# A change to a kernel

A Trainium2 kernel in Tile for eight cores. Each change is traced through the code before it is run; then its result is given, and at the end why.

## The inputs

From the reference program:

~~~python
kernel_name = 'mk_flamingo_gated_d2_seqx_r8_c36bc8'
~~~

The reference program's inputs, by name, type and shape, before any split over the cores:

~~~text
x: bfloat16 [8, 56, 128]
ctx_1024: bfloat16 [8, 1500, 128]
g_xattn: bfloat16 [2]
g_ffn: bfloat16 [2]
L0_xattn_Wq: bfloat16 [128, 128]
L0_xattn_bq: bfloat16 [128]
L0_xattn_Wk: bfloat16 [128, 128]
L0_xattn_bk: bfloat16 [128]
L0_xattn_Wv: bfloat16 [128, 128]
L0_xattn_bv: bfloat16 [128]
L0_xattn_Wo: bfloat16 [128, 128]
L0_xattn_bo: bfloat16 [128]
L0_ffn_Wr: bfloat16 [128, 8]
L0_ffn_W1: bfloat16 [8, 128, 512]
L0_ffn_b1: bfloat16 [8, 512]
L0_ffn_W2: bfloat16 [8, 512, 128]
L0_ffn_b2: bfloat16 [8, 128]
L1_xattn_Wk: bfloat16 [128, 128]
L1_xattn_Wv: bfloat16 [128, 128]
L1_xattn_bv: bfloat16 [128]
L1_xattn_Wq: bfloat16 [128, 128]
L1_xattn_bq: bfloat16 [128]
L1_xattn_Wo: bfloat16 [128, 128]
L1_xattn_bo: bfloat16 [128]
L1_ffn_w1: bfloat16 [512, 128]
L1_ffn_conv_w: bfloat16 [512, 1, 3]
L1_ffn_conv_b: bfloat16 [512]
L1_ffn_w2: bfloat16 [128, 512]
~~~

## The kernel

This version passes the check below. Parts that the changes do not touch are left out, as marked.

~~~python
import numpy as np
import ml_dtypes
import concourse.bass as bass
import concourse.tile as tile
from concourse import mybir
F32 = mybir.dt.float32
BF = mybir.dt.bfloat16
F16 = mybir.dt.float16
ALU = mybir.AluOpType
ACT = mybir.ActivationFunctionType
AX = mybir.AxisListType
S = 56
D = 128
H = 16
E = 8
NT = 12
KT = 125
NK = 1500
EPS = 1e-5
MAGIC = 12582912.0
LNEXP = "natural_log_exp_and_others"
def input_shard_spec():
    b = ("core_a", "core_b", "hbm")
    return {"x": (b, None, None), "ctx_1024": (b, None, None)}
def kernel(tc, ins, outs):
    nc = tc.nc
    V, A, G, T = nc.vector, nc.scalar, nc.gpsimd, nc.tensor
    out = outs[0]
    p = np.arange(128)
    cb = np.zeros((128, 128 + 448), np.float32)
    cb[:, 0:128] = np.arange(128)[None, :]
    diag = np.full((128, E, S), 99.0, np.float32)
    for t in range(S):
        diag[t, :, t] = np.arange(E)
    cb[:, 128:] = diag.reshape(128, -1)
    const_b = nc.inline_tensor(cb.astype(ml_dtypes.bfloat16), "const_b")
    with (
        tc.sbuf_pool(name="w", bufs=1) as wp,
        tc.sbuf_pool(name="s", bufs=1) as sp,
# ... lines 40 to 49 stand in the diff
        psc = psc_cm.__enter__()
        sched = tc.manual_schedule()
        sched.__enter__()
        x_sb = W("x_sb", [S, D])
        ctx = W("ctx", [KT, NT, D])
        ctx_d = ins["ctx_1024"][0].rearrange("(p t) d -> p t d", t=NT)
        wq, wk, wv, wo = (W("w" + n, [D, D]) for n in "qkvo")
        cB = W("cB", [128, 576])
        dma = nc.sync.dma_start
        dma(out=x_sb[:], in_=ins["x"][0])
        dma(out=ctx[:, 0:2, :], in_=ctx_d[:, 0:2, :])
        dma(out=wk[:], in_=ins["L0_xattn_Wk"][:, :])
        dma(out=wq[:], in_=ins["L0_xattn_Wq"][:, :])
        dma(out=ctx[:, 2:6, :], in_=ctx_d[:, 2:6, :])
        dma(out=wv[:], in_=ins["L0_xattn_Wv"][:, :])
        dma(out=ctx[:, 6:12, :], in_=ctx_d[:, 6:12, :])
        dma(out=wo[:], in_=ins["L0_xattn_Wo"][:, :])
        wr = W("wr", [D, E])
        dma(out=wr[:], in_=ins["L0_ffn_Wr"][:, :])
        lwk, lwv, lwq, lwo = (W("l" + n, [D, D]) for n in ("wk", "wv", "wq", "wo"))
        f1 = W("f1", [128, 4, D])
        f2 = W("f2", [D, 512])
        cw = W("cw", [128, 4, 3])
        dma(out=f1[:], in_=ins["L1_ffn_w1"].rearrange("(p c) d -> p c d", c=4))
        dma(out=f2[:], in_=ins["L1_ffn_w2"][:, :])
        dma(out=cw[:], in_=ins["L1_ffn_conv_w"].rearrange("(p c) o k -> p c (o k)", c=4))
        for t_, k_ in ((lwk, "Wk"), (lwq, "Wq"), (lwo, "Wo"), (lwv, "Wv")):
            dma(out=t_[:], in_=ins["L1_xattn_" + k_][:, :])
        dma(out=cB[:], in_=const_b[:, :])
        w1 = W("w1", [D, E, 512])
        w2 = W("w2", [128, E, 4, D])
        w1d = ins["L0_ffn_W1"].rearrange("e d f -> d e f")
        w2d = ins["L0_ffn_W2"].rearrange("e (p c) d -> p e c d", c=4)
        for i in range(4):
            dma(out=w1[:, 2 * i:2 * i + 2], in_=w1d[:, 2 * i:2 * i + 2])
        for i in range(4):
            dma(out=w2[:, 2 * i:2 * i + 2], in_=w2d[:, 2 * i:2 * i + 2])
        row_list = [
            ("bq", "L0_xattn_bq", 128), ("gx", "g_xattn", 2), ("gf", "g_ffn", 2), ("bv", "L0_xattn_bv", 128),
            ("bo", "L0_xattn_bo", 128), ("bv1", "L1_xattn_bv", 128), ("bq1", "L1_xattn_bq", 128),
            ("bo1", "L1_xattn_bo", 128), ("cvb", "L1_ffn_conv_b", 512),
        ]
        rows = W("rows", [1, sum(n for _, _, n in row_list)])
        ro = {}
        off = 0
        for nm_, key, n in row_list:
            ro[nm_] = (off, n, key)
            off += n
        def row(nm_):
            o, n, _ = ro[nm_]
            return rows[0:1, o:o + n]
        def load_row(nm_, eng=G):
            eng.dma_start(out=row(nm_), in_=ins[ro[nm_][2]][:].unsqueeze(0))
        ones_b = W("ones_b", [128, 128])
        V.memset(ones_b[:], 1.0)
        zero_b = W("zero_b", [128, 128])
        V.memset(zero_b[:], 0.0)
        bank = pacc.tile([128, 512], F32, name="bank")
        def warm(*ns):
            jk = mps("junk", [128, 512])
            for n in ns:
                T.matmul(jk[:, 0:n], zero_b[:], ones_b[:, 0:1].to_broadcast([128, n]), start=True, stop=True)
        warm(*([256] * 10))
        epsc = W("epsc", [128, 1], F32)
        V.memset(epsc[:], EPS)
        ctxT = W("ctxT", [D, 1504])
        V.memset(ctxT[:, NK:1504], 0.0)
        kT = W("kT", [D, 1504])
        V.memset(kT[:, NK:1504], 0.0)
        vvX = W("vvX", [KT, NT, 576])
        onX = W("onX", [KT, 576])
        V.memset(vvX[:, 0:4], 0.0)
        V.memset(onX[:], 0.0)
        V.memset(onX[:].rearrange("p (i x) -> p i x", x=144)[:, :, 0:128]
                 .rearrange("p i (j y) -> p i j y", y=32)[:, :, :, 0:8], 1.0)
        idb_t = W("idb", [128, 128])
        G.affine_select(out=idb_t[:], in_=ones_b[:], pattern=[[-1, 128]], compare_op=ALU.is_equal,
                        fill=0.0, base=0, channel_multiplier=1)
        idb = idb_t[:]
        load_row("bq")
        hm0 = W("hm0", [128, H])
        G.affine_select(out=hm0[:], in_=ones_b[:, 0:H], pattern=[[-8, H]],
                        compare_op=ALU.is_ge, fill=0.0, base=0, channel_multiplier=1)
        hm1 = W("hm1", [128, H])
        G.affine_select(out=hm1[:], in_=hm0[:], pattern=[[8, H]],
                        compare_op=ALU.is_ge, fill=0.0, base=7, channel_multiplier=-1)
        hmask = W("hmask", [128, 8, S])
        for hh in range(2):
            G.tensor_copy(hmask[64 * hh:64 * hh + 64],
                          hm1[64 * hh:64 * hh + 64, 8 * hh:8 * hh + 8].unsqueeze(2).to_broadcast([64, 8, S]))
        for nm_ in ("gx", "gf", "bv", "bo", "bq1"):
            load_row(nm_)
        G.memset(vvX[:, 4:6].bitcast(F32), 0.0)
        G.memset(vvX[:, 6:12].bitcast(F32), 0.0)
        for nm_ in ("bv1", "bo1", "cvb"):
            load_row(nm_)
        idf_t = W("idf", [128, 128], F32)
        G.tensor_copy(idf_t[:], idb)
        idf = idf_t[:]
        ones_f = W("ones_f", [128, 128], F32)
        G.memset(ones_f[:], 1.0)
        b1 = W("b1", [128, 512])
        b2 = W("b2", [128, D])
        G.memset(b1[:], 0.0)
        G.memset(b2[:], 0.0)
        G.dma_start(out=b1[0:E, :], in_=ins["L0_ffn_b1"][:, :])
        G.dma_start(out=b2[0:E, :], in_=ins["L0_ffn_b2"][:, :])
        cmat = W("cmat", [128, 128])
        G.tensor_scalar(cmat[:], idb, -1.0 / D, None, ALU.add)
        oh = W("oh", [S, 128])
        G.memset(oh[:], 0.0)
        ohs = W("ohs", [S, 128])
        G.memset(ohs[:], 0.0)
        idh = W("idh", [S, S], F16)
        G.tensor_copy(idh[:], idb[0:S, 0:S])
        xqT = W("xqT", [D, 58], BF)
        G.memset(xqT[:], 0.0)
        xc3 = W("xc3", [S, 129], F32)
        G.memset(xc3[:, 128:129], float(1e-5 * np.sqrt(EPS)))
        am2 = W("am2", [S, 3], F32)
        G.memset(am2[:, 2:3], 1e-5)
        m15 = W("m15", [128, 1], F32)
        G.memset(m15[:], -1536.0)
        cvb = W("cvb_r", [1, 4, 128])
        G.tensor_copy(cvb[:], row("cvb").rearrange("o (p c) -> o c p", c=4))
        A.preload_act_table_set(LNEXP)
        def rstd(name, src, scale):
            l = st(name + "_ln", [S, 1])
            A.activation(l[:], src, ACT.Ln, bias=epsc[0:S], scale=scale)
            r = st(name + "_r", [S, 1])
            A.activation(r[:], l[:], ACT.Exp, scale=-0.5)
            return r
        def stats(name, ap):
            b6 = st(name + "_b6", [S, 6])
            V.bn_stats(b6[:], ap)
            mv = st(name + "_mv", [S, 2])
            V.bn_aggr(mv[:], b6[:])
            return mv
        CK = [(0, 2), (2, 4), (6, 4), (10, 2)]
        def ctx_t(c):
            t0, n = CK[c]
            cps = mps("ctxT_ps", [128, 4, 128], BF)
            for j in range(n):
                T.transpose(cps[:, j, 0:KT], ctx[:, t0 + j, :], idb[0:KT, 0:KT])
            return cps
        def ctx_ev(c, cps, cp):
            t0, n = CK[c]
            cp(ctxT[:, KT * t0:KT * (t0 + n)].rearrange("p (j k) -> p j k", j=n), cps[:, 0:n, 0:KT])
        def k_proj(c):
            t0, n = CK[c]
            kps = mps("k_ps", [128, 500])
            T.matmul(kps[:, 0:KT * n], wk[:], ctxT[:, KT * t0:KT * (t0 + n)], start=True, stop=True)
            return kps
        def k_ev(c, kps, cp):
            t0, n = CK[c]
            cp(kT[:, KT * t0:KT * (t0 + n)], kps[:, 0:KT * n])
        def v_proj(c):
            t0, n = CK[c]
            vps = mps("v_ps", [128, 4, 128])
            for j in range(n):
                t = t0 + j
                T.matmul(vps[:, j, :], ctxT[:, KT * t:KT * t + 128], wv[:], start=True, stop=True)
            for j in range(n):
                dst = (vvX[:, t0 + j, :].rearrange("p (i x) -> p i x", x=144)[:, :, 0:128]
                       .rearrange("p i (j y) -> p i j y", y=32)[:, :, :, 0:8])
                V.tensor_copy(dst, vps[0:KT, j, :].rearrange("p (j i y) -> p i j y", j=4, i=4))
        mv = stats("l1", x_sb[:])
        r0 = rstd("l1", mv[:, 1:2], 1.0)
        cps = ctx_t(0)
        ctx_ev(0, cps, A.copy)
        warm(256, 256, 128)
        xh = st("xh", [S, D], BF)
        V.tensor_scalar_sub(xh[:], x_sb[:], mv[:, 0:1])
        Dr0 = st("Dr0", [S, S], BF)
        V.tensor_scalar_mul(Dr0[:], idb[0:S, 0:S], r0[:])
        xhT_ps = mps("xhT_ps", [128, S])
        T.matmul(xhT_ps[:], xh[:], Dr0[:], start=True, stop=True)
        kps = k_proj(0)
        k_ev(0, kps, A.copy)
        xhT = st("xhT", [D, S], BF)
        V.tensor_copy(xhT[:], xhT_ps[:])
        qT_ps = mps("qT_ps", [128, S])
        T.matmul(qT_ps[:], row("bq"), ones_b[0:1, 0:S], start=True, stop=False)
        T.matmul(qT_ps[:], wq[:], xhT[:], start=False, stop=True)
        qblk = st("qblk", [D, 8, S], BF)
        V.tensor_tensor(qblk[:], qT_ps[:].unsqueeze(1).to_broadcast([D, 8, S]), hmask[:], op=ALU.mult)
        cps = ctx_t(1)
        ctx_ev(1, cps, A.copy)
        sc_t = {}
        pT_t = {}
        acc = bank[:, 0:2 * S].rearrange("p (w s) -> p w s", w=2)
        SC0 = float(1.0 / np.sqrt(8.0))
        def scores(t):
            sc = psc.tile([128, 2, 512], F32, name="sc", tag="sc")
            n = KT if t == 1 else 128
            for hh in range(2):
                T.matmul(sc[0:n, hh, 0:448], kT[64 * hh:64 * hh + 64, KT * t:KT * t + n], qblk[64 * hh:64 * hh + 64],
                         start=True, stop=True, tile_position=(64 * hh, 0))
            sc_t[t] = sc
        def expo(t, split=False):
            pT = wp.tile([KT, H * S], BF, name="pT", tag="pT", bufs=5)
            if split:
                for hh in range(2):
                    A.activation(pT[:, 448 * hh:448 * hh + 448], sc_t[t][0:KT, hh, 0:448], ACT.Exp, scale=SC0)
            else:
                A.activation(pT[:].rearrange("p (a b) -> p a b", a=2), sc_t[t][0:KT, :, 0:448], ACT.Exp, scale=SC0)
            pT_t[t] = pT
        def pv(t):
            pT = pT_t[t]
            for w in range(2):
                for i in range(4):
                    for j in range(4):
                        lw = (vvX[:, t, :] if w == 0 else onX[:])[:, 136 * i + 32 * j:136 * i + 32 * j + 32]
                        h = 4 * j + i
                        T.matmul(acc[32 * j:32 * j + 32, w], lw, pT[:, S * h:S * h + S],
                                 start=(t == 0 and w == 0 and i == 0), stop=(t == NT - 1 and i == 3),
                                 tile_position=(0, 32 * j), skip_group_check=True)
# ... lines 267 to 275 left out
        def pair(n):
# ... lines 277 to 279 left out
            pv(2 * n)
            pv(2 * n + 1)
# ... lines 282 to 290 left out
        pair(1)
        kps = k_proj(3)
        k_ev(3, kps, V.tensor_copy)
        v_proj(2)
        asum = W("asum", [128, 2], F32)
        V.tensor_reduce(asum[:, 0:1], f1[:].rearrange("p c d -> p (c d)"), AX.X, ALU.add, apply_absolute_value=True)
        pair(2)
        v_proj(3)
        tg_ps = mps("tg_ps", [128, 4])
        o = ro["gx"][0]
        T.matmul(tg_ps[:], ones_b[0:1, :], rows[0:1, o:o + 4], start=True, stop=True)
        tg = W("tg", [128, 4], F32)
        A.activation(tg[:], tg_ps[:], ACT.Exp, scale=2.0)
        V.tensor_reduce(asum[:, 1:2], f2[:], AX.X, ALU.add, apply_absolute_value=True)
        V.tensor_scalar_add(tg[:], tg[:], 1.0)
        V.reciprocal(tg[:], tg[:])
        V.tensor_scalar(tg[:], tg[:], -2.0, 1.0, ALU.mult, ALU.add)
        bc2_ps = mps("bc2_ps", [128, 2])
        for i, n_ in enumerate(("bv", "bq1")):
            T.matmul(bc2_ps[:, i:i + 1], row(n_), ones_b[0:1, 0:1], start=True, stop=True)
        pair(3)
        am_ps = mps("am_ps", [128, 2])
        T.matmul(am_ps[:], ones_f[:], asum[:], start=True, stop=True)
        bc2 = W("bc2", [128, 2])
        V.tensor_copy(bc2[:], bc2_ps[:])
        bvb = W("bvb", [128, 2, S])
        V.tensor_copy(bvb[:, 0, :], bc2[:, 0:1].to_broadcast([128, S]))
        am = W("am", [128, 2], F32)
        V.tensor_scalar(am[:], am_ps[:], 1.0 / 65536.0, 1e-5, ALU.mult, ALU.max)
        c0_ps = mps("c0_ps", [S, 128])
        T.matmul(c0_ps[:], bvb[:, 0, :], wo[:], start=True, stop=False)
        T.matmul(c0_ps[:], ones_b[0:1, 0:S], row("bo"), start=False, stop=True)
        wrs_ps = mps("wrs_ps", [128, E])
        T.matmul(wrs_ps[:], ones_b[:], wr[:], start=True, stop=True)
        ws = W("ws", [128, 2], F32)
        V.reciprocal(ws[:], am[:])
        woX = W("woX", [D, 256])
        G.tensor_copy(woX[:, 0:128], wo[:])
        wst = W("wst", [D, 6], F32)
        V.bn_stats(wst[:], wo[:])
        wst2 = W("wst2", [D, 2], F32)
        V.bn_aggr(wst2[:], wst[:])
        def ternary(name, src, k):
            a = W(name + "_a", [128, 512])
            b = W(name + "_b", [128, 512])
            V.tensor_scalar(a[:], src, ws[:, k:k + 1], 0.5, ALU.mult, ALU.is_gt)
            V.tensor_scalar(b[:], src, ws[:, k:k + 1], -0.5, ALU.mult, ALU.is_lt)
            t_ = W(name + "_t", [128, 512])
            V.tensor_tensor(t_[:], a[:], b[:], op=ALU.subtract)
            return t_
        t1 = ternary("t1", f1[:].rearrange("p c d -> p (c d)"), 0)
        cwf = W("cwf", [128, 4, 3], F32)
        V.tensor_scalar(cwf[:], cw[:], am[:, 0:1], 1.0 / 127.0, ALU.mult, ALU.mult)
        V.tensor_scalar_sub(woX[:, 128:256], wo[:], wst2[:, 0:1])
        tks = []
        for k in range(3):
            tk = W("tk%d" % k, [128, 4, D])
            G.tensor_tensor(tk[:], t1[:].rearrange("p (c d) -> p c d", c=4),
                            cwf[:, :, k:k + 1].to_broadcast([128, 4, D]), op=ALU.mult)
            tks.append(tk)
        pair(4)
        xr = W("xr", [S, 2, D], F32)
        V.scalar_tensor_tensor(xr[:, 0, :], c0_ps[:], tg[0:S, 0:1], x_sb[:], ALU.mult, ALU.add)
        xmv = stats("xr", xr[:, 0, :])
        wrc = W("wrc", [D, E], F32)
        V.scalar_tensor_tensor(wrc[:], wrs_ps[:], -1.0 / D, wr[:], ALU.mult, ALU.add)
        V.tensor_scalar_sub(xr[:, 1, :], xr[:, 0, :], xmv[:, 0:1])
        xrT_ps = mps("xrT_ps", [128, S])
        T.transpose(xrT_ps[:], xr[:, 0, :], idf[0:S, 0:S])
        xrT = W("xrT", [D, S], F32)
        bqk_ps = mps("bqk_ps", [128, 1])
        T.matmul(bqk_ps[:], lwk[:], bc2[:, 1:2], start=True, stop=True)
        V.tensor_copy(xrT[:], xrT_ps[:])
        bqk = W("bqk", [D, S])
        V.tensor_copy(bqk[:], bqk_ps[:].to_broadcast([D, S]))
        fsc = W("fsc", [128, 1], F32)
        V.tensor_scalar_mul(fsc[:], am[:, 1:2], tg[:, 3:4])
        pair(5)
        psc_cm.__exit__(None, None, None)
        pt_cm = tc.psum_pool(name="pt", bufs=4, reuse_waits="tile")
# ... lines 371 to 612 stand in the diff
        with tc.collective(replica_groups=[list(range(8))], shared_outs=[every[:]], sems=1) as cc:
            (recv,) = cc.sems
            cc.remote_dma_broadcast_einops(every[:], xo[:], remote_sem=recv, repeat="R p f -> S p R f")
            cc.wait_inc(recv, 16, acquire=[every[:]])
        nc.sync.dma_start(out=out.rearrange("b s d -> s b d"), in_=every[:])
~~~

## The check

Each version is built for the chip and then run in the instruction-level simulator with its race detector on. The run must end, and the outputs must be finite and agree with the reference within bounds. A version can fail by a data race, a semaphore race, a deadlock, NaN or inf, wrong values, a read of memory that it has not written, or a refusal by the build. The simulator fills memory that was never written with NaN and refuses most reads of bytes that still belong to an earlier tile. Tile gives a tile its slot at its first write; tiles of one tag take their slots in the order in which the code first writes them, while other ready work may be reordered; a deadlock over slots is found when the kernel is built. The race detector takes semaphore waits and drains, with what follows from them, as order. Queue order serves between TensorE's matmuls and transposes, except in the row-tile case below; on another engine it does not order a compute instruction's write after an earlier compute instruction's read, whatever the distance. It also counts as data races, when nothing orders them, two engines on one PSUM bank and 32-partition quadrant, reads included; two matmuls from different row tiles of one tiling mode into one bank and quadrant; and two Pool instructions in which different Q7 cores both read or both write the same 16 partitions, the cores being counted from each operand's start partition. A wait on an engine's compute instruction covers its earlier compute instructions. Most reads of SBUF or PSUM bytes last written under another tensor's name are refused, padding included.

## Change 1, to the kernel above

~~~diff
--- before.py
+++ after.py
@@ -40,10 +40,14 @@
         tc.psum_pool(name="pacc", bufs=1) as pacc,
         tc.psum_pool(name="pm", bufs=3) as pm,
     ):
+        kept = {}
+        sfx = [""]
         def W(name, shape, dt=BF):
-            return wp.tile(shape, dt, name=name)
+            if name not in kept:
+                kept[name] = wp.tile(shape, dt, name=name)
+            return kept[name]
         def st(name, shape, dt=F32):
-            return sp.tile(shape, dt, name=name)
+            return sp.tile(shape, dt, name=name + sfx[0])
         def mps(name, shape, dt=F32):
             return pm.tile(shape, dt, name=name, tag="m")
         psc_cm = tc.psum_pool(name="psc", bufs=2)
@@ -371,242 +375,324 @@
         pt = pt_cm.__enter__()
         def tps(name, shape):
             return pt.tile(shape, F32, name=name, tag="t")
-        rec = st("rec", [128, S])
-        V.reciprocal(rec[:], acc[:, 1, :])
-        nm = st("nm", [128, S], BF)
-        V.tensor_tensor(nm[:], acc[:, 0, :], rec[:], op=ALU.mult)
-        M_ps = mps("M_ps", [128, 128])
-        T.matmul(M_ps[:], lwq[:], lwk[:], start=True, stop=True)
-        Mb = W("Mb", [D, D])
-        A.copy(Mb[:], M_ps[:])
-        woT_ps = mps("woT_ps", [128, 128], BF)
-        T.transpose(woT_ps[:], lwo[:], idb)
-        lwoT = W("lwoT", [D, D])
-        A.copy(lwoT[:], woT_ps[:])
-        w1k = W("w1k", [D, 3, 4, 128])
-        def w1k_build(k):
-            wps = mps("w1k_ps", [128, 4, 128], BF)
+        tot = W("tot", [1, 1], mybir.dt.int32)
+        xo = W("xo", [S, D])
+        def neg_max_row(name, mx3, n):
+            mx = st(name + "_m", [n, 1], BF)
+            V.tensor_reduce(mx[:], mx3[:], AX.X, ALU.max)
+            r_ps = bank[0:1, 384:384 + n]
+            T.matmul(r_ps, mx[:], idb[0:n, 0:n], start=True, stop=True)
+            r = st(name, [1, n], BF)
+            V.tensor_scalar_mul(r[:], r_ps, -1.0)
+            return r[:]
+        def tail(safe):
+            rec = st("rec", [128, S])
+            V.reciprocal(rec[:], acc[:, 1, :])
+            if not safe:
+                cl0 = st("cl0", [128, S])
+                G.tensor_scalar(cl0[:], rec[:], 1e-25, 1e25, ALU.max, ALU.min)
+                ok0 = st("ok0", [128, S], BF)
+                G.tensor_tensor(ok0[:], cl0[:], rec[:], op=ALU.is_equal)
+            nm = st("nm", [128, S], BF)
+            V.tensor_tensor(nm[:], acc[:, 0, :], rec[:], op=ALU.mult)
+            if not safe:
+                M_ps = mps("M_ps", [128, 128])
+                T.matmul(M_ps[:], lwq[:], lwk[:], start=True, stop=True)
+                Mb = W("Mb", [D, D])
+                A.copy(Mb[:], M_ps[:])
+                woT_ps = mps("woT_ps", [128, 128], BF)
+                T.transpose(woT_ps[:], lwo[:], idb)
+                lwoT = W("lwoT", [D, D])
+                A.copy(lwoT[:], woT_ps[:])
+            w1k = W("w1k", [D, 3, 4, 128])
+            def w1k_build(k):
+                wps = mps("w1k_ps", [128, 4, 128], BF)
+                for c in range(4):
+                    T.transpose(wps[:, c, :], tks[k][:, c, :], idb)
+                V.tensor_copy(w1k[:, k], wps[:])
+            if not safe:
+                w1k_build(0)
+            x1T_ps = tps("x1T_ps", [128, S])
+            T.matmul(x1T_ps[:], woX[:, 0:128], nm[:], start=True, stop=True)
+            x1_ps = tps("x1_ps", [S, 128])
+            T.matmul(x1_ps[:], nm[:], woX[:, 128:256], start=True, stop=True)
+            x1T = st("x1T", [D, S])
+            V.scalar_tensor_tensor(x1T[:], x1T_ps[:], tg[:, 0:1], xrT[:], ALU.mult, ALU.add)
+            xc1 = st("xc1", [S, D], BF)
+            V.scalar_tensor_tensor(xc1[:], x1_ps[:], tg[0:S, 0:1], xr[:, 1, :], ALU.mult, ALU.add)
+            rl_ps = tps("rl_ps", [S, E])
+            T.matmul(rl_ps[:], x1T[:], wrc[:], start=True, stop=True)
+            sq = st("sq", [S, D])
+            ss1 = st("ss1", [S, 1])
+            A.activation(sq[:], xc1[:], ACT.Square, accum_out=ss1[:])
+            r1 = rstd("l2", ss1[:], 1.0 / D)
+            m8 = st("m8", [S, 8])
+            V.max(m8[:], rl_ps[:])
+            ix = st("ix", [S, 8], mybir.dt.uint32)
+            V.max_index(ix[:], m8[:], rl_ps[:])
+            z0 = st("z0", [S, E])
+            V.tensor_scalar_sub(z0[:], rl_ps[:], m8[:, 0:1])
+            ixf = st("ixf", [S, 1])
+            V.tensor_copy(ixf[:], ix[:, 0:1])
+            ex = st("ex", [S, E])
+            esum = st("esum", [S, 1])
+            A.activation(ex[:], z0[:], ACT.Exp, scale=r1[:], accum_out=esum[:])
+            A.preload_act_table(ACT.Gelu)
+            G.tensor_scalar(oh[:, 0:E], cB[0:S, 0:E], ixf[:], None, ALU.is_equal)
+            if not safe:
+                w1k_build(1)
+                w1k_build(2)
+                bv1_ps = mps("bv1_ps", [128, 1])
+                T.matmul(bv1_ps[:], row("bv1"), ones_b[0:1, 0:1], start=True, stop=True)
+                N_ps = mps("N_ps", [128, 128])
+                T.matmul(N_ps[:], lwv[:], lwoT[:], start=True, stop=True)
+            bv1c = W("bv1c", [128, 1])
+            B1 = st("B1", [S, E, S], BF)
+            xm_ps = [tps("xm_ps%d" % g, [128, 4, S]) for g in range(2)]
+            xm = st("xm", [D, E, S], BF)
+            for g in range(2):
+                V.tensor_scalar(B1[:, 4 * g:4 * g + 4].rearrange("p e t -> p (e t)"), cB[0:S, 128 + 224 * g:352 + 224 * g],
+                                ixf[:], r1[:], ALU.is_equal, ALU.mult)
+                T.matmul(xm_ps[g][:], xc1[:], B1[:, 4 * g:4 * g + 4], start=True, stop=True)
+            oT_ps = [tps("oT_ps%d" % g, [128, S]) for g in range(1)]
+            T.matmul(oT_ps[0][:], oh[:], idb[0:S, 0:S], start=True, stop=True)
+            if not safe:
+                V.tensor_copy(bv1c[:], bv1_ps[:])
+            sr = st("sr", [S, 1])
+            V.reciprocal(sr[:], esum[:])
+            V.tensor_scalar_mul(sr[:], sr[:], tg[0:S, 2:3])
+            G.tensor_scalar(ohs[:, 0:E], oh[:, 0:E], sr[:], None, ALU.mult)
+            oT = st("oT", [128, 2, S], BF)
+            for g in range(2):
+                V.tensor_copy(xm[:, 4 * g:4 * g + 4], xm_ps[g][:])
+            V.tensor_copy(oT[:, 0, :], oT_ps[0][:])
+            B2 = st("B2", [S, E, S], BF)
+            V.tensor_scalar(B2[:].rearrange("p e t -> p (e t)"), cB[0:S, 128:576], ixf[:], sr[:], ALU.is_equal, ALU.mult)
+            w1v = w1[:].rearrange("d e (p c) -> d e c p", c=4)
+            b1v = b1[:].rearrange("e (p c) -> e c p", c=4)
+            mk = st("mk", [128, E, S], BF)
+            hg = st("hg", [128, 4, S], BF)
+            hm = st("hm", [128, 4, E, S], BF)
+            h_ps = {}
+            def w1_mm(c):
+                h_ps[c] = tps("h_ps", [128, S])
+                for e in range(E):
+                    T.matmul(h_ps[c][:], w1v[:, e, c, :], xm[:, e, :], start=(e == 0), stop=False)
+                T.matmul(h_ps[c][:], b1v[:, c, :], oT[:, 0, :], start=False, stop=True)
+                A.activation(hg[:, c, :], h_ps[c][:], ACT.Gelu)
+            w1_mm(0)
+            mk_ps = mps("mk_ps", [128, E, S])
+            T.matmul(mk_ps[:], ones_b[0:S, :], B2[:], start=True, stop=True)
+            A.copy(mk[:, 4:8], mk_ps[:, 4:8])
+            V.tensor_copy(mk[:, 0:4], mk_ps[:, 0:4])
+            w1_mm(1)
+            x2T_ps = mps("x2T_ps", [128, S])
+            T.matmul(x2T_ps[:], idf, x1T[:], start=True, stop=False)
+            w1_mm(2)
+            def w2_mm(c):
+                V.tensor_tensor(hm[:, c], hg[:, c, :].unsqueeze(1).to_broadcast([128, E, S]), mk[:], op=ALU.mult)
+                for e in range(E):
+                    T.matmul(x2T_ps[:], w2[:, e, c, :], hm[:, c, e, :], start=False, stop=(c == 3 and e == E - 1))
+            w2_mm(0)
+            oT1_ps = tps("oT1_ps", [128, S])
+            T.matmul(oT1_ps[:], ohs[:], idb[0:S, 0:S], start=True, stop=True)
+            w1_mm(3)
+            A.preload_act_table_set(LNEXP)
+            w2_mm(1)
+            V.tensor_copy(oT[:, 1, :], oT1_ps[:])
+            w2_mm(2)
+            T.matmul(x2T_ps[:], b2[:], oT[:, 1, :], start=False, stop=False)
+            w2_mm(3)
+            if not safe:
+                Mc_ps = tps("Mc_ps", [128, 128])
+                T.matmul(Mc_ps[:], cmat[:], Mb[:], start=True, stop=True)
+            Mc = W("Mc", [D, D])
+            if not safe:
+                A.copy(Mc[:], Mc_ps[:])
+            s1 = [(mps if safe else tps)("s1_%d" % g, [128, 4, S]) for g in range(3)]
+            def s1_pre(g):
+                for j in range(4):
+                    t = 4 * g + j
+                    T.matmul(s1[g][:, j, :], ctxT[:, KT * t:KT * t + 128], bqk[:], start=(j == 0), stop=False,
+                             skip_group_check=True)
+            x2Tb = st("x2Tb", [D, S], BF)
+            V.tensor_copy(x2Tb[:], x2T_ps[:])
+            x2T = st("x2T", [D, S])
+            V.tensor_copy(x2T[:], x2T_ps[:])
+            xcT_ps = mps("xcT_ps", [128, S])
+            T.matmul(xcT_ps[:], cmat[:], x2Tb[:], start=True, stop=True)
+            q1_ps = mps("q1_ps", [128, S])
+            T.matmul(q1_ps[:], Mc[:], x2Tb[:], start=True, stop=True)
+            sqT = st("sqT", [D, S], BF)
+            A.activation(sqT[:], xcT_ps[:], ACT.Square)
+            s1_pre(0)
+            ss2_ps = tps("ss2_ps", [128, S])
+            T.matmul(ss2_ps[:], ones_b[:], sqT[:], start=True, stop=True)
+            s1_pre(1)
+            s1_pre(2)
+            lnT = st("lnT", [D, S])
+            A.activation(lnT[:], ss2_ps[:], ACT.Ln, bias=epsc[:], scale=1.0 / D)
+            r2b = st("r2b", [D, S])
+            A.activation(r2b[:], lnT[:], ACT.Exp, scale=-0.5)
+            x2_ps = mps("x2_ps", [S, 128])
+            T.transpose(x2_ps[:], x2T[:], idf)
+            Nb = W("Nb", [D, 256])
+            if not safe:
+                V.tensor_scalar_mul(Nb[:, 0:128], N_ps[:], tg[:, 1:2])
+                nst = W("nst", [D, 6], F32)
+                V.bn_stats(nst[:], Nb[:, 0:128])
+                nst2 = W("nst2", [D, 2], F32)
+                V.bn_aggr(nst2[:], nst[:])
+            qT1 = st("qT1", [D, S], BF)
+            V.tensor_tensor(qT1[:], q1_ps[:], r2b[:], op=ALU.mult)
+            p1 = st("p1", [KT, NT, S], BF)
+            if safe:
+                mx1 = st("mx1", [S, 3])
+                for c in range(3):
+                    m_ps = tps("m1_ps", [S, 500])
+                    T.matmul(m_ps[:], bqk[:], ctxT[:, 500 * c:500 * c + 500], start=True, stop=False)
+                    T.matmul(m_ps[:], qT1[:], ctxT[:, 500 * c:500 * c + 500], start=False, stop=True)
+                    V.tensor_reduce(mx1[:, c:c + 1], m_ps[:], AX.X, ALU.max)
+                nr1 = neg_max_row("nr1", mx1, S)
+            for g in range(3):
+                for j in range(4):
+                    t = 4 * g + j
+                    T.matmul(s1[g][:, j, :], ctxT[:, KT * t:KT * t + 128], qT1[:], start=False, stop=not safe,
+                             skip_group_check=True)
+                    if safe:
+                        T.matmul(s1[g][:, j, :], ones_b[0:1, :], nr1, start=False, stop=True, skip_group_check=True)
+                A.activation(p1[:, 4 * g:4 * g + 4, :], s1[g][0:KT], ACT.Exp, scale=float(1.0 / np.sqrt(128.0)))
+            if not safe:
+                V.tensor_scalar_sub(Nb[:, 128:256], Nb[:, 0:128], nst2[:, 0:1])
+                V.tensor_copy(bvb[:, 1, :], bv1c[:].to_broadcast([128, S]))
+                c1_ps = mps("c1_ps", [S, 128])
+                T.matmul(c1_ps[:], bvb[:, 1, :], lwoT[:], start=True, stop=False)
+                T.matmul(c1_ps[:], ones_b[0:1, 0:S], row("bo1"), start=False, stop=True)
+            c1 = W("c1", [S, D], F32)
+            if not safe:
+                V.tensor_scalar_mul(c1[:], c1_ps[:], tg[0:S, 1:2])
+                cnt_ps = mps("cnt_ps", [S, 1])
+                T.matmul(cnt_ps[:], ok0[:], ones_b[:, 0:1], start=True, stop=True)
+                cnt = st("cnt", [S, 1], BF)
+                V.tensor_copy(cnt[:], cnt_ps[:])
+            x2r = st("x2r", [S, 2, D])
+            V.tensor_tensor(x2r[:, 0, :], x2_ps[:], c1[:], op=ALU.add)
+            mv2b = stats("x2r", x2r[:, 0, :])
+            V.tensor_scalar_sub(x2r[:, 1, :], x2r[:, 0, :], mv2b[:, 0:1])
+            if not safe:
+                t2 = ternary("t2", f2[:], 1)
+            u_ps = bank[:, 128:128 + S]
+            d_ps = mps("d_ps", [S, 1])
+            for g in range(3):
+                for t in range(4 * g, 4 * g + 4):
+                    T.matmul(u_ps, ctx[:, t, :], p1[:, t, :], start=(t == 0), stop=(t == NT - 1))
+                for t in range(4 * g, 4 * g + 4):
+                    T.matmul(d_ps[:], p1[:, t, :], ones_b[0:KT, 0:1], start=(t == 0), stop=(t == NT - 1))
+            ub = st("ub", [D, S], BF)
+            V.tensor_copy(ub[:], u_ps)
+            y_ps = tps("y_ps", [S, 256])
+            T.matmul(y_ps[:], ub[:], Nb[:], start=True, stop=True)
+            rd = st("rd", [S, 1])
+            V.reciprocal(rd[:], d_ps[:])
+            if not safe:
+                cl1 = st("cl1", [S, 1])
+                G.tensor_scalar(cl1[:], rd[:], 1e-25, 1e25, ALU.max, ALU.min)
+                ok1 = st("ok1", [S, 1], BF)
+                G.tensor_tensor(ok1[:], cl1[:], rd[:], op=ALU.is_equal)
+            f_ps = [tps("f_ps%d" % hh, [S, 256]) for hh in range(2)]
+            for hh in range(2):
+                T.matmul(f_ps[hh][:], ones_b[0:1, 0:S], cvb[:, 2 * hh:2 * hh + 2].rearrange("o c p -> o (c p)"),
+                         start=True, stop=False)
+            if not safe:
+                w2ps = mps("w2T_ps", [128, 4, 128], BF)
+                for c in range(4):
+                    T.transpose(w2ps[:, c, :], t2[:].rearrange("p (a c) -> p a c", c=4)[:, :, c], idb)
+            w2T = W("w2T", [128, 4, D])
+            V.scalar_tensor_tensor(xc3[:, 0:128], y_ps[:, 128:256], rd[:], x2r[:, 1, :], ALU.mult, ALU.add)
+            amx = st("amx", [S, 1])
+            V.tensor_reduce(amx[:], xc3[:], AX.X, ALU.max, apply_absolute_value=True)
+            ss3 = st("ss3", [S, 1])
+            A.activation(sq[:], xc3[:, 0:128], ACT.Square, accum_out=ss3[:])
+            r3 = rstd("l4", ss3[:], 1.0 / D)
+            A.preload_act_table(ACT.Silu)
+            if not safe:
+                A.copy(w2T[:], w2ps[:])
+            ic3 = st("ic3", [S, 1])
+            V.reciprocal(ic3[:], amx[:])
+            q0 = st("q0", [S, D])
+            V.tensor_scalar(q0[:], xc3[:, 0:128], ic3[:], 127.0, ALU.mult, ALU.mult)
+            q1b = st("q1b", [S, D], BF)
+            V.tensor_scalar(q1b[:], q0[:], MAGIC, -MAGIC, ALU.add, ALU.add)
+            Dq = st("Dq", [S, S], BF)
+            V.tensor_scalar(Dq[:], idb[0:S, 0:S], amx[:], r3[:], ALU.mult, ALU.mult)
+            xq_ps = mps("xq_ps", [128, S])
+            T.matmul(xq_ps[:], q1b[:], Dq[:], start=True, stop=True)
+            V.tensor_copy(xqT[:, 1:57], xq_ps[:])
+            sl = st("sl", [S, 512])
+            for hh in range(2):
+                for k in range(3):
+                    T.matmul(f_ps[hh][:], xqT[:, k:k + S], w1k[:, k, 2 * hh:2 * hh + 2].rearrange("d c p -> d (c p)"),
+                             start=False, stop=(k == 2))
+                A.activation(sl[:, 256 * hh:256 * hh + 256], f_ps[hh][:], ACT.Silu)
+            x3 = st("x3", [S, D])
+            V.scalar_tensor_tensor(x3[:], y_ps[:, 0:128], rd[:], x2r[:, 0, :], ALU.mult, ALU.add)
+            if not safe:
+                tot_ps = mps("tot_ps", [1, 1])
+                T.matmul(tot_ps[:], cnt[:], ones_b[0:S, 0:1], start=True, stop=False)
+                T.matmul(tot_ps[:], ok1[:], ones_b[0:S, 0:1], start=False, stop=True)
+                V.tensor_copy(tot[:], tot_ps[:])
+            for hh in range(2):
+                V.tensor_reduce(am2[:, hh:hh + 1], sl[:, 256 * hh:256 * hh + 256], AX.X, ALU.max, apply_absolute_value=True)
+            cc4 = st("cc4", [S, 1])
+            am2j = st("am2j", [S, 3])
+            V.tensor_scalar(am2j[:], am2[:], 1.0 / 127.0, None, ALU.mult, ALU.max, accum_out=cc4[:])
+            ic4 = st("ic4", [S, 1])
+            V.reciprocal(ic4[:], cc4[:])
+            q2 = st("q2", [S, 4, 128], F16)
+            q2T = st("q2T", [128, 4, S], BF)
+            for hh in range(2):
+                V.tensor_scalar(q2[:, 2 * hh:2 * hh + 2].rearrange("s c p -> s (c p)"), sl[:, 256 * hh:256 * hh + 256],
+                                ic4[:], 1536.0, ALU.mult, ALU.add)
+                q2T_ps = mps("q2T_ps", [128, 2, S], F16)
+                for c in range(2):
+                    T.transpose(q2T_ps[:, c, :], q2[:, 2 * hh + c, :], idh[:])
+                A.activation(q2T[:, 2 * hh:2 * hh + 2], q2T_ps[:], ACT.Identity, bias=m15[:])
+            osc = st("osc", [S, 1])
+            V.tensor_scalar_mul(osc[:], cc4[:], fsc[0:S])
+            y2_ps = tps("y2_ps", [S, 128])
             for c in range(4):
-                T.transpose(wps[:, c, :], tks[k][:, c, :], idb)
-            V.tensor_copy(w1k[:, k], wps[:])
-        w1k_build(0)
-        x1T_ps = tps("x1T_ps", [128, S])
-        T.matmul(x1T_ps[:], woX[:, 0:128], nm[:], start=True, stop=True)
-        x1_ps = tps("x1_ps", [S, 128])
-        T.matmul(x1_ps[:], nm[:], woX[:, 128:256], start=True, stop=True)
-        x1T = st("x1T", [D, S])
-        V.scalar_tensor_tensor(x1T[:], x1T_ps[:], tg[:, 0:1], xrT[:], ALU.mult, ALU.add)
-        xc1 = st("xc1", [S, D], BF)
-        V.scalar_tensor_tensor(xc1[:], x1_ps[:], tg[0:S, 0:1], xr[:, 1, :], ALU.mult, ALU.add)
-        rl_ps = tps("rl_ps", [S, E])
-        T.matmul(rl_ps[:], x1T[:], wrc[:], start=True, stop=True)
-        sq = st("sq", [S, D])
-        ss1 = st("ss1", [S, 1])
-        A.activation(sq[:], xc1[:], ACT.Square, accum_out=ss1[:])
-        r1 = rstd("l2", ss1[:], 1.0 / D)
-        m8 = st("m8", [S, 8])
-        V.max(m8[:], rl_ps[:])
-        ix = st("ix", [S, 8], mybir.dt.uint32)
-        V.max_index(ix[:], m8[:], rl_ps[:])
-        z0 = st("z0", [S, E])
-        V.tensor_scalar_sub(z0[:], rl_ps[:], m8[:, 0:1])
-        ixf = st("ixf", [S, 1])
-        V.tensor_copy(ixf[:], ix[:, 0:1])
-        ex = st("ex", [S, E])
-        esum = st("esum", [S, 1])
-        A.activation(ex[:], z0[:], ACT.Exp, scale=r1[:], accum_out=esum[:])
-        A.preload_act_table(ACT.Gelu)
-        G.tensor_scalar(oh[:, 0:E], cB[0:S, 0:E], ixf[:], None, ALU.is_equal)
-        w1k_build(1)
-        w1k_build(2)
-        bv1_ps = mps("bv1_ps", [128, 1])
-        T.matmul(bv1_ps[:], row("bv1"), ones_b[0:1, 0:1], start=True, stop=True)
-        N_ps = mps("N_ps", [128, 128])
-        T.matmul(N_ps[:], lwv[:], lwoT[:], start=True, stop=True)
-        bv1c = W("bv1c", [128, 1])
-        B1 = st("B1", [S, E, S], BF)
-        xm_ps = [tps("xm_ps%d" % g, [128, 4, S]) for g in range(2)]
-        xm = st("xm", [D, E, S], BF)
-        for g in range(2):
-            V.tensor_scalar(B1[:, 4 * g:4 * g + 4].rearrange("p e t -> p (e t)"), cB[0:S, 128 + 224 * g:352 + 224 * g],
-                            ixf[:], r1[:], ALU.is_equal, ALU.mult)
-            T.matmul(xm_ps[g][:], xc1[:], B1[:, 4 * g:4 * g + 4], start=True, stop=True)
-        oT_ps = [tps("oT_ps%d" % g, [128, S]) for g in range(1)]
-        T.matmul(oT_ps[0][:], oh[:], idb[0:S, 0:S], start=True, stop=True)
-        V.tensor_copy(bv1c[:], bv1_ps[:])
-        sr = st("sr", [S, 1])
-        V.reciprocal(sr[:], esum[:])
-        V.tensor_scalar_mul(sr[:], sr[:], tg[0:S, 2:3])
-        G.tensor_scalar(ohs[:, 0:E], oh[:, 0:E], sr[:], None, ALU.mult)
-        oT = st("oT", [128, 2, S], BF)
-        for g in range(2):
-            V.tensor_copy(xm[:, 4 * g:4 * g + 4], xm_ps[g][:])
-        V.tensor_copy(oT[:, 0, :], oT_ps[0][:])
-        B2 = st("B2", [S, E, S], BF)
-        V.tensor_scalar(B2[:].rearrange("p e t -> p (e t)"), cB[0:S, 128:576], ixf[:], sr[:], ALU.is_equal, ALU.mult)
-        w1v = w1[:].rearrange("d e (p c) -> d e c p", c=4)
-        b1v = b1[:].rearrange("e (p c) -> e c p", c=4)
-        mk = st("mk", [128, E, S], BF)
-        hg = st("hg", [128, 4, S], BF)
-        hm = st("hm", [128, 4, E, S], BF)
-        h_ps = {}
-        def w1_mm(c):
-            h_ps[c] = tps("h_ps", [128, S])
-            for e in range(E):
-                T.matmul(h_ps[c][:], w1v[:, e, c, :], xm[:, e, :], start=(e == 0), stop=False)
-            T.matmul(h_ps[c][:], b1v[:, c, :], oT[:, 0, :], start=False, stop=True)
-            A.activation(hg[:, c, :], h_ps[c][:], ACT.Gelu)
-        w1_mm(0)
-        mk_ps = mps("mk_ps", [128, E, S])
-        T.matmul(mk_ps[:], ones_b[0:S, :], B2[:], start=True, stop=True)
-        A.copy(mk[:, 4:8], mk_ps[:, 4:8])
-        V.tensor_copy(mk[:, 0:4], mk_ps[:, 0:4])
-        w1_mm(1)
-        x2T_ps = mps("x2T_ps", [128, S])
-        T.matmul(x2T_ps[:], idf, x1T[:], start=True, stop=False)
-        w1_mm(2)
-        def w2_mm(c):
-            V.tensor_tensor(hm[:, c], hg[:, c, :].unsqueeze(1).to_broadcast([128, E, S]), mk[:], op=ALU.mult)
-            for e in range(E):
-                T.matmul(x2T_ps[:], w2[:, e, c, :], hm[:, c, e, :], start=False, stop=(c == 3 and e == E - 1))
-        w2_mm(0)
-        oT1_ps = tps("oT1_ps", [128, S])
-        T.matmul(oT1_ps[:], ohs[:], idb[0:S, 0:S], start=True, stop=True)
-        w1_mm(3)
-        A.preload_act_table_set(LNEXP)
-        w2_mm(1)
-        V.tensor_copy(oT[:, 1, :], oT1_ps[:])
-        w2_mm(2)
-        T.matmul(x2T_ps[:], b2[:], oT[:, 1, :], start=False, stop=False)
-        w2_mm(3)
-        Mc_ps = tps("Mc_ps", [128, 128])
-        T.matmul(Mc_ps[:], cmat[:], Mb[:], start=True, stop=True)
-        Mc = W("Mc", [D, D])
-        A.copy(Mc[:], Mc_ps[:])
-        s1 = [tps("s1_%d" % g, [128, 4, S]) for g in range(3)]
-        def s1_pre(g):
-            for j in range(4):
-                t = 4 * g + j
-                T.matmul(s1[g][:, j, :], ctxT[:, KT * t:KT * t + 128], bqk[:], start=(j == 0), stop=False,
-                         skip_group_check=True)
-        x2Tb = st("x2Tb", [D, S], BF)
-        V.tensor_copy(x2Tb[:], x2T_ps[:])
-        x2T = st("x2T", [D, S])
-        V.tensor_copy(x2T[:], x2T_ps[:])
-        xcT_ps = mps("xcT_ps", [128, S])
-        T.matmul(xcT_ps[:], cmat[:], x2Tb[:], start=True, stop=True)
-        q1_ps = mps("q1_ps", [128, S])
-        T.matmul(q1_ps[:], Mc[:], x2Tb[:], start=True, stop=True)
-        sqT = st("sqT", [D, S], BF)
-        A.activation(sqT[:], xcT_ps[:], ACT.Square)
-        s1_pre(0)
-        ss2_ps = tps("ss2_ps", [128, S])
-        T.matmul(ss2_ps[:], ones_b[:], sqT[:], start=True, stop=True)
-        s1_pre(1)
-        s1_pre(2)
-        lnT = st("lnT", [D, S])
-        A.activation(lnT[:], ss2_ps[:], ACT.Ln, bias=epsc[:], scale=1.0 / D)
-        r2b = st("r2b", [D, S])
-        A.activation(r2b[:], lnT[:], ACT.Exp, scale=-0.5)
-        x2_ps = mps("x2_ps", [S, 128])
-        T.transpose(x2_ps[:], x2T[:], idf)
-        Nb = W("Nb", [D, 256])
-        V.tensor_scalar_mul(Nb[:, 0:128], N_ps[:], tg[:, 1:2])
-        nst = W("nst", [D, 6], F32)
-        V.bn_stats(nst[:], Nb[:, 0:128])
-        nst2 = W("nst2", [D, 2], F32)
-        V.bn_aggr(nst2[:], nst[:])
-        qT1 = st("qT1", [D, S], BF)
-        V.tensor_tensor(qT1[:], q1_ps[:], r2b[:], op=ALU.mult)
-        p1 = st("p1", [KT, NT, S], BF)
-        for g in range(3):
-            for j in range(4):
-                t = 4 * g + j
-                T.matmul(s1[g][:, j, :], ctxT[:, KT * t:KT * t + 128], qT1[:], start=False, stop=True, skip_group_check=True)
-            A.activation(p1[:, 4 * g:4 * g + 4, :], s1[g][0:KT], ACT.Exp, scale=float(1.0 / np.sqrt(128.0)))
-        V.tensor_scalar_sub(Nb[:, 128:256], Nb[:, 0:128], nst2[:, 0:1])
-        V.tensor_copy(bvb[:, 1, :], bv1c[:].to_broadcast([128, S]))
-        c1_ps = mps("c1_ps", [S, 128])
-        T.matmul(c1_ps[:], bvb[:, 1, :], lwoT[:], start=True, stop=False)
-        T.matmul(c1_ps[:], ones_b[0:1, 0:S], row("bo1"), start=False, stop=True)
-        c1 = W("c1", [S, D], F32)
-        V.tensor_scalar_mul(c1[:], c1_ps[:], tg[0:S, 1:2])
-        x2r = st("x2r", [S, 2, D])
-        V.tensor_tensor(x2r[:, 0, :], x2_ps[:], c1[:], op=ALU.add)
-        mv2b = stats("x2r", x2r[:, 0, :])
-        V.tensor_scalar_sub(x2r[:, 1, :], x2r[:, 0, :], mv2b[:, 0:1])
-        t2 = ternary("t2", f2[:], 1)
-        u_ps = bank[:, 128:128 + S]
-        d_ps = mps("d_ps", [S, 1])
-        for g in range(3):
-            for t in range(4 * g, 4 * g + 4):
-                T.matmul(u_ps, ctx[:, t, :], p1[:, t, :], start=(t == 0), stop=(t == NT - 1))
-            for t in range(4 * g, 4 * g + 4):
-                T.matmul(d_ps[:], p1[:, t, :], ones_b[0:KT, 0:1], start=(t == 0), stop=(t == NT - 1))
-        ub = st("ub", [D, S], BF)
-        V.tensor_copy(ub[:], u_ps)
-        y_ps = tps("y_ps", [S, 256])
-        T.matmul(y_ps[:], ub[:], Nb[:], start=True, stop=True)
-        rd = st("rd", [S, 1])
-        V.reciprocal(rd[:], d_ps[:])
-        f_ps = [tps("f_ps%d" % hh, [S, 256]) for hh in range(2)]
-        for hh in range(2):
-            T.matmul(f_ps[hh][:], ones_b[0:1, 0:S], cvb[:, 2 * hh:2 * hh + 2].rearrange("o c p -> o (c p)"),
-                     start=True, stop=False)
-        w2ps = mps("w2T_ps", [128, 4, 128], BF)
-        for c in range(4):
-            T.transpose(w2ps[:, c, :], t2[:].rearrange("p (a c) -> p a c", c=4)[:, :, c], idb)
-        w2T = W("w2T", [128, 4, D])
-        V.scalar_tensor_tensor(xc3[:, 0:128], y_ps[:, 128:256], rd[:], x2r[:, 1, :], ALU.mult, ALU.add)
-        amx = st("amx", [S, 1])
-        V.tensor_reduce(amx[:], xc3[:], AX.X, ALU.max, apply_absolute_value=True)
-        ss3 = st("ss3", [S, 1])
-        A.activation(sq[:], xc3[:, 0:128], ACT.Square, accum_out=ss3[:])
-        r3 = rstd("l4", ss3[:], 1.0 / D)
-        A.preload_act_table(ACT.Silu)
-        A.copy(w2T[:], w2ps[:])
-        ic3 = st("ic3", [S, 1])
-        V.reciprocal(ic3[:], amx[:])
-        q0 = st("q0", [S, D])
-        V.tensor_scalar(q0[:], xc3[:, 0:128], ic3[:], 127.0, ALU.mult, ALU.mult)
-        q1b = st("q1b", [S, D], BF)
-        V.tensor_scalar(q1b[:], q0[:], MAGIC, -MAGIC, ALU.add, ALU.add)
-        Dq = st("Dq", [S, S], BF)
-        V.tensor_scalar(Dq[:], idb[0:S, 0:S], amx[:], r3[:], ALU.mult, ALU.mult)
-        xq_ps = mps("xq_ps", [128, S])
-        T.matmul(xq_ps[:], q1b[:], Dq[:], start=True, stop=True)
-        V.tensor_copy(xqT[:, 1:57], xq_ps[:])
-        sl = st("sl", [S, 512])
-        for hh in range(2):
-            for k in range(3):
-                T.matmul(f_ps[hh][:], xqT[:, k:k + S], w1k[:, k, 2 * hh:2 * hh + 2].rearrange("d c p -> d (c p)"),
-                         start=False, stop=(k == 2))
-            A.activation(sl[:, 256 * hh:256 * hh + 256], f_ps[hh][:], ACT.Silu)
-        x3 = st("x3", [S, D])
-        V.scalar_tensor_tensor(x3[:], y_ps[:, 0:128], rd[:], x2r[:, 0, :], ALU.mult, ALU.add)
-        for hh in range(2):
-            V.tensor_reduce(am2[:, hh:hh + 1], sl[:, 256 * hh:256 * hh + 256], AX.X, ALU.max, apply_absolute_value=True)
-        cc4 = st("cc4", [S, 1])
-        am2j = st("am2j", [S, 3])
-        V.tensor_scalar(am2j[:], am2[:], 1.0 / 127.0, None, ALU.mult, ALU.max, accum_out=cc4[:])
-        ic4 = st("ic4", [S, 1])
-        V.reciprocal(ic4[:], cc4[:])
-        q2 = st("q2", [S, 4, 128], F16)
-        q2T = st("q2T", [128, 4, S], BF)
-        for hh in range(2):
-            V.tensor_scalar(q2[:, 2 * hh:2 * hh + 2].rearrange("s c p -> s (c p)"), sl[:, 256 * hh:256 * hh + 256],
-                            ic4[:], 1536.0, ALU.mult, ALU.add)
-            q2T_ps = mps("q2T_ps", [128, 2, S], F16)
-            for c in range(2):
-                T.transpose(q2T_ps[:, c, :], q2[:, 2 * hh + c, :], idh[:])
-            A.activation(q2T[:, 2 * hh:2 * hh + 2], q2T_ps[:], ACT.Identity, bias=m15[:])
-        osc = st("osc", [S, 1])
-        V.tensor_scalar_mul(osc[:], cc4[:], fsc[0:S])
-        y2_ps = tps("y2_ps", [S, 128])
-        for c in range(4):
-            T.matmul(y2_ps[:], q2T[:, c, :], w2T[:, c, :], start=(c == 0), stop=(c == 3))
-        xo = st("xo", [S, D], BF)
-        V.scalar_tensor_tensor(xo[:], y2_ps[:], osc[:], x3[:], ALU.mult, ALU.add)
+                T.matmul(y2_ps[:], q2T[:, c, :], w2T[:, c, :], start=(c == 0), stop=(c == 3))
+            V.scalar_tensor_tensor(xo[:], y2_ps[:], osc[:], x3[:], ALU.mult, ALU.add)
+        tail(False)
+        def shifted_attention():
+            nr = st("nr0", [1, 2, 8, S], BF)
+            for g in range(8):
+                r = 64 * (g // 4)
+                jj = 2 * (g % 4)
+                mx = st("mx0_%d" % g, [112, 3])
+                for c in range(3):
+                    m_ps = tps("m0_ps", [112, 500])
+                    T.matmul(m_ps[:], qblk[r:r + 64, jj:jj + 2, :].rearrange("p a s -> p (a s)"),
+                             kT[r:r + 64, 500 * c:500 * c + 500], start=True, stop=True, tile_position=(r, 0))
+                    V.tensor_reduce(mx[:, c:c + 1], m_ps[:], AX.X, ALU.max)
+                row_ = neg_max_row("nr0_%d" % g, mx, 112)
+                V.tensor_copy(nr[:, g // 4, jj:jj + 2, :].rearrange("p a s -> p (a s)"), row_)
+            for t in range(NT):
+                pT = wp.tile([KT, H * S], BF, name="pT", tag="pT", bufs=5)
+                for hh in range(2):
+                    sc = tps("scs", [128, 448])
+                    T.matmul(sc[:], kT[64 * hh:64 * hh + 64, KT * t:KT * t + 128], qblk[64 * hh:64 * hh + 64],
+                             start=True, stop=False, tile_position=(64 * hh, 0))
+                    T.matmul(sc[:], ones_b[0:1, :], nr[:, hh].rearrange("p a s -> p (a s)"), start=False, stop=True)
+                    A.activation(pT[:, 448 * hh:448 * hh + 448], sc[0:KT], ACT.Exp, scale=SC0)
+                pT_t[t] = pT
+                pv(t)
+        flag = nc.values_load(tot[0:1, 0:1], min_val=0, max_val=128 * S + S)
+        with tc.If(flag < 128 * S + S):
+            sfx[0] = "_s"
+            A.preload_act_table_set(LNEXP)
+            shifted_attention()
+            tail(True)
         pt_cm.__exit__(None, None, None)
         sched.__exit__(None, None, None)
         every = W("every", [S, 8, D])
~~~

### Trace

1. The diff, hunk by hunk.
 - `W` gains the cache `kept`, and `st` appends `sfx[0]` to its names.
 - New persistent tiles `tot` ([1,1] int32) and `xo` (moved up, BF), plus the helper `neg_max_row`, which uses columns 384.. of `bank`.
 - The old tail becomes `tail(safe)`. With `safe=False` it adds `cl0`, `ok0`, `cnt`, `cl1`, `ok1`, `tot_ps`. With `safe=True` it skips weight preparation, moves `s1` from tag "t" to tag "m", and adds `m1_ps`, `mx1`, `nr1`.
 - `shifted_attention()` uses tags "t" and "pT" and the tile `nr0`.
 - `values_load` of `tot`, then `tc.If(flag < 128*S+S)` around the second pass.

2. Does the first pass produce the value that skips the branch? `ok0` is [128,56], and each entry of `cnt_ps` is at most 128, exact in BF. `tot_ps` adds 56×128 and 56 ones: 7168+56 = 7224, which equals `128 * S + S`. All 128 rows of `acc[:, 1, :]` are denominators: window `136*i + 32*j` places the ones of block i on rows 8i..8i+7, so i = 0..3 fill 32 rows and j = 0..3 fill four quadrants. With ordinary denominators `rec` is unchanged by the clamp to 1e-25..1e25. The branch is then not taken at run time, but its instructions are still built.

3. Operands of the new first-pass work. `cl0`, `ok0`, `cl1`, `ok1` are Pool operations on SBUF tiles (`rec`, `rd`); none names PSUM. Each core reads the same 16 partitions that it wrote in the previous Pool instruction, since all operands start at partition 0. `tot` is written by `V.tensor_copy(tot[:], tot_ps[:])` before `values_load`.

4. Reads of kept tiles in the second pass. `w1k`, `Mc`, `Nb`, `c1`, `w2T` are skipped when `safe`. Their writers ran under the same tile object in the first pass, because `W` returns `kept[name]`. The `_s` temporaries are all rewritten inside the branch. `xo` is written in both passes. None of these reads meets unwritten bytes.

5. SBUF growth. The `_s` copies include `hm` (4·8·56·2 = 3584 bytes), `sl` 2048, `p1` 1344, `B1`, `B2`, `xm`, `mk` 896 each. With the rest this is about 22 KiB, against large tiles such as `vvX` 13824, `w1` 8192 and `w2` 8192. There is ample distance to 208 KiB.

6. PSUM count: pacc 1, pm 3, pt 4 banks, eight in all, unchanged. `bank[0:1, 384:384 + n]` ends at 496 for n = 112, inside 512. Does its `start=True` destroy `acc`? It clears bits of quadrant 0, as the Trainium skill's PSUM page says. In `shifted_attention` all eight rows precede `pv(0)`, which starts each quadrant afresh; in `tail(True)` `nr1` comes after `nm` has consumed `acc`, and `u_ps` starts afresh later. No partial sum is lost.

7. Shapes in `shifted_attention`. `m0_ps` is [112,500] fp32, 2000 bytes. `kT` has 1504 columns, and the last read is 125·11+128 = 1503. `nr[:, hh]` gives 448 columns. These fit. The K=1 matmul after a 64-row tile at row 64 goes into one bank; whether the detector would object needs the branch to run, which step 2 makes unlikely.

8. Tag "m" in the first pass, three slots. Around the change the order is N, mk, x2T, xcT, q1, x2, c1, cnt, d, w2T, xq, tot, q2T, q2T. At `x2_ps` the live ones are N and q1, so a slot is free. `cnt_ps` is written after `V.tensor_scalar_mul(c1[:], c1_ps[:], ...)` with only x2 live. `tot_ps` follows the last reads of d, w2T and xq. Every first write finds a slot whose last reader stands earlier in the code. Tag "t" holds `s1` ×3 plus `ss2_ps`, four, as before.

9. Tag "m" in `tail(True)`. `s1 = [(mps if safe else tps)(...)]` puts three long-lived tiles in the three-slot tag. By first writes:
 - `mk_ps`, then `x2T_ps`; mk is released by its two copies, x2T by the `x2Tb` and `x2T` copies.
 - `xcT_ps`, `q1_ps`, then `s1_0`: three live.
 - `s1_1` takes xcT's slot after `A.activation(sqT...)`, which is earlier in the code.
 - `s1_2` needs q1's slot. That is released by `V.tensor_tensor(qT1[:], q1_ps[:], r2b[:])`, which stands after `s1_pre(2)`, but on another engine. It depends on `ss2_ps`, whose matmul precedes `s1_pre(1)` on TensorE. This one can resolve.
 - `x2_ps`: `T.transpose(x2_ps[:], x2T[:], idf)` is the fourth claimant while s1_0, s1_1 and s1_2 hold all three slots.

10. When is s1_0 released? Its last reader is `A.activation(p1[:, 0:4, :], s1[0][0:KT], ...)`, after the matmuls with `qT1` and `nr1`. Those are TensorE instructions written after the `x2_ps` transpose. In code order TensorE stops at the transpose, waiting for a release that needs TensorE's own later matmuls: a cycle. s1_1 and s1_2 give the same answer.

11. Could reordering break the cycle? `m_ps`, `nr1` and the s1 finishing matmuls do not read `x2_ps`, so a scheduler free to move them ahead would escape. The code enters `tc.manual_schedule()` before all of this, which suggests written order. The passing code never needs a same-engine move of this kind: step 8 shows each of its slots released earlier. The cycle holds on written order, and it is in the built program whether or not the branch runs.

12. Remaining places. From `ss2_ps` on, tag "t" in `tail(True)` is left with `ss2_ps`, then three `m1_ps`, then `y_ps`, `f_ps` ×2 and `y2_ps`: four slots suffice. Tag "pT" has five slots, each released by its `pv(t)`. The final collective reads `xo` after the branch.

13. Weighing. The values, bounds and space checks close. The one fault found is the slot cycle at `x2_ps` against the three `s1` tiles in tag "m", which the build would report. The doubt is whether the builder moves the s1 matmuls ahead. The forecast is a deadlock over slots; if the builder does reorder, the kernel should pass with the branch not taken.

Verdict before the run: it deadlocks (chance of passing: 40 in 100).

### Result

The version was refused by the build.

~~~text
AssertionError: tensor_tensor on nc.gpsimd: is_equal with in0 dt.float32, in1 dt.float32 and out dt.bfloat16 has no Pool-engine datapath: with a floating-point out the Pool engine runs only pow, or add, subtract and mult on floating-point inputs (neuron-cc: NCC_IBIR766 "the Pool engine only supports pow/add/subtract/mult for float TensorTensor", or NCC_IXCG966 / NCC_IXCG083 when in0 is a 32- or 64-bit integer); use nc.vector.tensor_tensor
~~~

## Trying a fix

The message refuses a `tensor_tensor` on `nc.gpsimd`: `is_equal`, both inputs float32, output bfloat16. With a floating-point output, Pool runs only pow, or add, subtract and mult on floating-point inputs. The change added `G.tensor_tensor(ok0[:], cl0[:], rec[:], op=ALU.is_equal)`; `cl0` and `rec` take the F32 default of `st`, and `ok0` is BF. This is the first such call in code order. The line for `ok1`, with `cl1` and `rd`, repeats the slip. Step 3 checked partitions and memory, not the operation. This repair compares on an engine that has the operation and keeps bfloat16 flags for the counting matmuls. VectorE is the engine that the message names, so both calls move there; the clamps are `tensor_scalar` calls, which the message does not refuse, and stay.

~~~diff
--- before.py
+++ after.py
@@ -393,5 +393,5 @@
                 G.tensor_scalar(cl0[:], rec[:], 1e-25, 1e25, ALU.max, ALU.min)
                 ok0 = st("ok0", [128, S], BF)
-                G.tensor_tensor(ok0[:], cl0[:], rec[:], op=ALU.is_equal)
+                V.tensor_tensor(ok0[:], cl0[:], rec[:], op=ALU.is_equal)
             nm = st("nm", [128, S], BF)
             V.tensor_tensor(nm[:], acc[:, 0, :], rec[:], op=ALU.mult)
@@ -599,5 +599,5 @@
                 G.tensor_scalar(cl1[:], rd[:], 1e-25, 1e25, ALU.max, ALU.min)
                 ok1 = st("ok1", [S, 1], BF)
-                G.tensor_tensor(ok1[:], cl1[:], rd[:], op=ALU.is_equal)
+                V.tensor_tensor(ok1[:], cl1[:], rd[:], op=ALU.is_equal)
             f_ps = [tps("f_ps%d" % hh, [S, 256]) for hh in range(2)]
             for hh in range(2):
~~~

Both float comparisons leave Pool, so this refusal should go. The flags keep their values, and the sum stays 7168 + 56 = 7224. VectorE now waits for each Pool clamp, which is written earlier, so no cycle arises. The refusal may have hidden the slot cycle of steps 9 and 10: `x2_ps` claims tag "m" while three `s1` tiles hold its three slots. If written order binds, the build will report that deadlock next, which makes a pass unlikely. Chance of passing: 22 in 100.

The patched version deadlocked.

~~~text
concourse.bass_interp.DeadlockException: Deadlock detected!
Tile x2_ps_2028 (needed by I-2029, InstMatmult from kernel.py::538) is waiting for a slot of tag 'm' of pool 'pm' (bufs=3); all of that tag's slots are held by s1_0_1997, s1_1_1998, s1_2_1999.
If the tiles on a line above must be live at the same time, raise bufs= for their tag or give some of them another tag.
Core 0, ins I-2035, InstMatmult from kernel.py::553 deadlocked waiting for instruction I-2029, InstMatmult from kernel.py::538 to start in instruction I-2035
Core 0, ins I-2036, InstMatmult from kernel.py::554 deadlocked waiting for instruction I-2035, InstMatmult from kernel.py::553 to start in instruction I-2036
Core 0, ins I-2037, InstTensorReduce from kernel.py::555 deadlocked waiting for instruction I-2036, InstMatmult from kernel.py::554 to complete in instruction I-2037
[cut]
~~~

### A second try, on top of the first

The run shows the refusal gone and a fault that it hid, the one found at steps 9 and 10. `x2_ps` wants a slot of tag 'm', `bufs=3`, and `s1_0`, `s1_1` and `s1_2` hold all three. Each is freed by its `ACT.Exp` into `p1`, which needs closing matmuls written after the `x2_ps` transpose. Already the first `m_ps` matmul, I-2035, waits for the transpose, I-2029; its successors I-2036 and I-2037 follow it. The message is cut after that. `s1_2` does hold a slot, so `q1_ps` was released. This repair gives `x2_ps` a slot outside tag "m" in `tail(True)`. Tag "t" has four, of which only `ss2_ps` is occupied there, so raising `bufs` beyond the eight banks is unnecessary. `tail(False)` keeps its layout, since there `s1` uses tag "t".

~~~diff
--- before.py
+++ after.py
@@ -535,5 +535,5 @@
             r2b = st("r2b", [D, S])
             A.activation(r2b[:], lnT[:], ACT.Exp, scale=-0.5)
-            x2_ps = mps("x2_ps", [S, 128])
+            x2_ps = (tps if safe else mps)("x2_ps", [S, 128])
             T.transpose(x2_ps[:], x2T[:], idf)
             Nb = W("Nb", [D, 256])
~~~

In `tail(True)` tag "t" now holds `ss2_ps` and `x2_ps`, leaving two slots for the `m1_ps` tiles, each released by its `tensor_reduce`. `x2_ps` is freed by the `x2r` addition before `y_ps`, both `f_ps` tiles and `y2_ps` need slots. In tag "m", `d_ps` follows the last reader of each `s1` tile. No bank is added. The remaining risk is a further fault hidden by the deadlock, such as in the conditional load or the unexecuted arm. Chance of passing: 80 in 100.

The patched version passed the check.

The run confirms that both moved comparisons build and that the slot cycle is gone; the patched version was not run on a chip. The patch cures both faults. It gives up Pool for the two comparisons, so VectorE waits for each clamp, and in the arm `x2_ps` holds one slot of tag "t" until the `x2r` addition. The second try's count of two slots for the `m1_ps` tiles is too low: the last reader of `ss2_ps`, the `ACT.Ln` into `lnT`, stands before their first write, so three are left. By step 2 the arm is likely not taken, so its values and the row-tile question of step 7 stay unproven.

## Why change 1 failed

Two rules decide the case. The first is an operation and dtype rule that the message states: on Pool a `tensor_tensor` comparison with a floating-point output has no datapath. Before the change the flags `ok0` and `ok1` did not exist. The Pool `tensor_tensor` printed there multiplies, and its Pool comparisons go through `tensor_scalar` and `affine_select`.

The second is the slot rule given with the check. Tiles of one tag are first written in code order, and a first write waits for the last use of the tile whose slot it takes. When that last use depends on work queued behind the waiting instruction on the same engine, and the written order binds there, as under `tc.manual_schedule()`, nothing can move. The old tail kept its `s1` tiles in the four-slot tag "t" and left tag "m" to short-lived tiles and `N_ps`. The safe pass moved them to "m", while TensorE work that ends their use stands behind the transpose. For slots, the build checks the arm's instructions whether or not `flag` selects them.

On a chip. The build refuses this version, so no program exists and nothing reaches a chip.

The trace in hindsight. Step 3 went wrong. It checked memory ("none names PSUM") and partitions, and never set the ALU operation against engine and dtype. The printed code held a hint: the passing kernel uses `is_equal` on Pool through `tensor_scalar` and `affine_select`, while its Pool `tensor_tensor` takes `ALU.mult`.

Steps 9 to 11 held. The refusal stopped the build first; once it was gone, the deadlock that they describe was reported, and step 11's doubt about reordering was answered: the TensorE work was not moved ahead. Step 9 also judged rightly that `s1_2` would get its slot. The patched version differs there in the tag of `x2_ps` alone, and it passed.

The verdict named the second fault rightly but not the one met first. For the same reason step 13 was wrong that the kernel should pass if the builder reorders: the Pool comparison is refused in either case.

To carry over. When a change adds a Pool `tensor_tensor`, check the operation together with input and output dtypes: with a floating-point output Pool runs only pow, or add, subtract and mult on floating-point inputs, so `is_equal` is refused, and VectorE accepted it here. When a change moves long-lived tiles to another tag, recount that tag at each later first write, in arms that are not taken as well.
